# A change to a kernel

A Trainium2 kernel in raw Bass. Each change is traced through the code before it is run; then its result is given, and at the end why.

## The inputs

From the reference program:

~~~python
kernel_name = 'mk_xattn_ffn_d1_seqx_r8_5c8827'
~~~

The reference program's inputs, by name, type and shape:

~~~text
x: float32 [1, 1024, 128]
ctx_1024: float32 [1, 6404, 128]
L0_xattn_w_cq: float32 [128]
L0_xattn_b_cq: float32 []
L0_xattn_w_c: float32 [128]
L0_xattn_b_c: float32 []
L0_xattn_w_q: float32 [128]
L0_xattn_b_q: float32 []
L0_xattn_W_l: float32 [128, 512]
L0_xattn_b_l: float32 [128]
L0_ffn_wr: float32 [128, 8]
L0_ffn_br: float32 [8]
L0_ffn_w1: float32 [8, 128, 512]
L0_ffn_b1: float32 [8, 512]
L0_ffn_w2: float32 [8, 512, 128]
L0_ffn_b2: float32 [8, 128]
~~~

## The kernel

This version passes the check below. Parts that the changes do not touch are left out, as marked.

~~~python
import concourse.bass as bass
from concourse import mybir
from contextlib import ExitStack
# ... lines 4 to 9 stand in the diff
P = 128
def build(nc, x, ctxT, ctx, w_cq, w_c, w_q, b3, wlT, b_l, wr, br, w1, b1, w2, b2, out):
    N, D = x.shape
    Q = ctx.shape[0]
    E, _, F = w1.shape
    T = N // P
    QT = -(-Q // P)
# ... lines 17 to 19 left out
    FC = F // P
    CH = 512
    NCH = -(-Q // CH)
    GR = 2 * CH
    NG = -(-Q // GR)
    TW = GR // P
    TAILP = QP - (NG - 1) * GR
# ... lines 27 to 32 stand in the diff
    def tiles(e):
        return range(e * TW, min((e + 1) * TW, QT))
    es = ExitStack()
    with es:
        def sb(name, shape, dt=F32):
# ... lines 38 to 51 stand in the diff
        S = sb("S", [P, Q])
        Pf = sb("Pf", [P, 3, GR])
        Phl = sb("Phl", [P, 3, 2, GR], F16)
# ... lines 55 to 60 stand in the diff
        st = sb("st", [P, T, 6])
        rstd = sb("rstd", [P, T])
        sc1 = sb("sc1", [P, T])
        sc2 = sb("sc2", [P, T])
        mxp = sb("mxp", [P, NG])
        mx = sb("mx", [P, T])
        negb = sb("negb", [P, T])
# ... lines 68 to 70 left out
        otmp = sb("otmp", [P, D])
# ... lines 72 to 75 left out
        wl = sb("wl", [P, 4, D])
        blr = sb("blr", [1, D])
        Mrow = sb("Mrow", [P, T])
        m1 = sb("m1", [P, 1])
        m2 = sb("m2", [1, 1])
        nM = sb("nM", [P, 1])
        eb = sb("eb", [P, T])
        es1 = sb("es1", [P, 1])
        Bi = sb("Bi", [P, 1])
        q2c = sb("q2c", [P, 1])
# ... lines 86 to 104 stand in the diff
        psO = es.enter_context(nc.psum_tensor("psO", [P, CH], F32))
# ... lines 106 to 111 stand in the diff
        qtail_landed = sem("qtail_landed")
        late_landed = sem("late_landed")
        w1_landed = sem("w1_landed")
        w2_landed = sem("w2_landed")
        out_landed = sem("out_landed")
        consts_ready = sem("consts_ready")
        tail_zeroed = sem("tail_zeroed")
# ... lines 119 to 134 left out
        high_done = sem("high_done")
        low_done = sem("low_done")
        low_pool_done = sem("low_pool_done")
        pv_done = sem("pv_done")
        o_small = sem("o_small")
        o_out = sem("o_out")
        post_pe = sem("post_pe")
# ... lines 142 to 152 stand in the diff
            j0, j1 = n * 8, min(n * 8 + 8, QT)
            return stageN[:, j0 * D:j1 * D].rearrange("p (j d) -> p j d", d=D), j0, j1
        LOW_POOL = (3,)
        LOW_DVE = [e for e in range(NG) if e not in LOW_POOL]
        def wait_low(eng, t, e):
            if e in LOW_POOL:
                eng.wait_ge(low_pool_done, t * len(LOW_POOL) + LOW_POOL.index(e) + 1)
            else:
                eng.wait_ge(low_done, t * len(LOW_DVE) + LOW_DVE.index(e) + 1)
        def piece(e):
            n, w = len(tiles(e)), cols(e, GR)[1] - e * GR
            buf = Phl[:, e % 3, :, :] if e < NG - 1 else Ptail[:, :, :]
            return (buf.rearrange("p a w -> p (a w)"), buf[:, 0, 0:w], buf[:, 1, 0:w],
                    PT[:, 2 * e * TW:2 * e * TW + 2 * n, :])
        @block.sync
        def _(sp):
            sp.dma_start(x_sb[:, :, :], x.rearrange("(t p) d -> p t d", p=P)).then_inc(x_landed, 16)
            for n in range(NG):
                a, b = cols(n, GR)
                sp.dma_start(stageT[:, a:b], ctxT[:, a:b]).then_inc(qT_landed[n], 16)
            for n in range(NG):
                j0, j1 = n * 8, min(n * 8 + 8, QF)
                sp.dma_start(stageN[:, j0 * D:j1 * D].rearrange("p (j d) -> p j d", d=D),
                             ctx[j0 * P:j1 * P, :].rearrange("(j p) d -> p j d", p=P)).then_inc(qn_landed[n], 16)
# ... lines 177 to 188 stand in the diff
                    sp.wait_ge(pv_done, (t - 1) * NG + e + 1)
                else:
                    sp.wait_ge(qn_ready, e + 1)
                src, _, _, dst = piece(e)
                sp.dma_start_transpose(dst, src).then_inc(pT_landed[e], 16)
# ... lines 194 to 204 stand in the diff
            nc.gpsimd.memset(ones[:, :], 1.0).then_inc(consts_ready, 1)
            pool.wait_ge(consts_ready, 2)
            nc.gpsimd.affine_select(out=idf[:, :], in_=idf[:, :], compare_op=ALU.not_equal, fill=1.0, base=0,
# ... lines 208 to 215 stand in the diff
                nc.gpsimd.tensor_tensor(qTl[:, a:b], stageT[:, a:b], qTh[:, a:b],
                                        ALU.subtract).then_inc(qTl_pool_ready, 1)
            for n in range(NG):
                pool.wait_ge(qnh_ready, n + 1)
# ... lines 220 to 231 stand in the diff
                act.dma_start(vecs[:, i:i + 1], v.rearrange("(p o) -> p o", o=1)).then_inc(small_landed, 16)
            act.dma_start(b3s[:, :], b3.rearrange("(p o) -> p o", o=1)).then_inc(small_landed, 16)
# ... lines 234 to 241 stand in the diff
                a, b = cols(n, GR)
                act.wait_ge(qT_landed[n], 16)
                nc.scalar.copy(qTh[:, a:b], stageT[:, a:b]).then_inc(qTh_ready, 1)
            for n in range(NG):
                act.wait_ge(qn_landed[n], 16)
                if n == NG - 1:
                    act.wait_ge(qtail_landed, 16)
                src, j0, j1 = ctx_rows(n)
                nc.scalar.copy(qn[:, j0:j1, 0, :], src).then_inc(qnh_ready, 1)
            def exp_piece(t, e):
# ... lines 252 to 256 left out
                elif not isinstance(t, int):
                    wait_low(act, t - 1, (NG - 1, 4, 5)[e])
                nc.scalar.activation(Pf[:, e % 3, 0:b - a], S[:, a:b], ACT.Exp, bias=negb[:, bass.ds(t, 1)],
                                     accum_out=Lp[:, bass.ds(t * NG + e, 1)]).then_inc(exp_done, 1)
            def high(t, e, has_prev):
                act.wait_ge(exp_done, t * NG + e + 1)
                if e == NG - 1 and has_prev:
# ... lines 264 to 269 stand in the diff
                    act.wait_ge(pT_landed[e + 3], 16 * t)
                _, hi, _, _ = piece(e)
                nc.scalar.copy(hi, Pf[:, e % 3, 0:hi.shape[1]]).then_inc(high_done, 1)
            def step(t, has_prev):
                for e in range(NG):
                    exp_piece(t, e)
                    high(t, e, has_prev)
            step(0, False)
            with act.Fori(1, T) as t:
                step(t, True)
            act.wait_ge(post_dve, 3)
            nc.scalar.activation(eb[:, :], Mrow[:, :], ACT.Exp, bias=nM[:, :],
# ... lines 282 to 296 stand in the diff
            def link(ins):
                chain[0] += 1
                ins.then_inc(dve_chain, 1)
                dve.wait_ge(dve_chain, chain[0])
            def layernorm(src, dst, done, sqrt_sem, sqrt_at, ready_sem):
                for t in range(T):
                    last = nc.vector.bn_stats(out=st[:, t, :], in_=src[:, t, :])
                link(last)
                for t in range(T):
                    last = nc.vector.bn_aggr(out=mv[:, t, :], in_=st[:, t, :])
                link(last)
                nc.vector.tensor_scalar(sc2[:, :], mv[:, :, 1], EPS, None, ALU.add).then_inc(ready_sem, 1)
                dve.wait_ge(sqrt_sem, sqrt_at)
                link(nc.vector.reciprocal(rstd[:, :], sc1[:, :]))
                link(nc.vector.tensor_tensor(sc1[:, :], rstd[:, :], rstd[:, :], ALU.mult))
                link(nc.vector.tensor_tensor(sc1[:, :], sc1[:, :], sc2[:, :], ALU.mult))
                link(nc.vector.tensor_scalar(sc1[:, :], sc1[:, :], -0.5, 1.5, ALU.mult, ALU.add))
                link(nc.vector.tensor_tensor(rstd[:, :], rstd[:, :], sc1[:, :], ALU.mult))
                for t in range(T):
                    nc.vector.tensor_scalar(dst[:, t, :], src[:, t, :], mv[:, t, 0:1], rstd[:, t:t + 1],
                                            ALU.subtract, ALU.mult).then_inc(done, 1)
            dve.wait_ge(x_landed, 16)
            layernorm(x_sb, c_sb, c_ready, sqrt_ready, 1, var_ready)
            dve.wait_ge(small_landed, 16 * NSMALL)
            link(nc.vector.tensor_scalar(vecs16[:, :], vecs[:, 0:2], GS, None, ALU.mult))
            nc.vector.tensor_copy(b3r[:, :], b3s[:, :].broadcast_to([3, T])).then_inc(g_ready, 1)
            for h in range(2):
                a, b = h * CH, (h + 1) * CH
                dve.wait_ge(cT_in_psum, h + 1)
                nc.vector.tensor_copy(cT[:, a:b], psT[h][:, :])
                link(nc.vector.tensor_scalar(g32[:, a:b], psT[h][:, :], vecs16[:, 0:1], vecs16[:, 1:2],
                                             ALU.mult, ALU.add))
                link(nc.vector.tensor_copy(gh[:, a:b], g32[:, a:b]))
                nc.vector.tensor_tensor(gl[:, a:b], g32[:, a:b], gh[:, a:b], ALU.subtract).then_inc(g_ready, 1)
            def low_qT(n):
                a, b = cols(n, GR)
                dve.wait_ge(qTh_ready, n + 1)
                nc.vector.tensor_tensor(qTl[:, a:b], stageT[:, a:b], qTh[:, a:b],
                                        ALU.subtract).then_inc(qTl_ready, 1)
            def scores(u, n, has_prev):
                a, b = cols(n, GR)
                dve.wait_ge(scores_in_psum, u * NG + n + 1)
                if has_prev:
# ... lines 340 to 342 left out
                nc.vector.tensor_scalar(out=S[:, a:b], in0=psS[n % 3][:, 0:b - a], scalar1=1.0 / GS, scalar2=None,
                                        op0=ALU.mult, op1=ALU.max,
                                        accum_out=mxp[:, n:n + 1]).then_inc(scores_out, 1)
            def row_max(u):
                dve.wait_ge(scores_out, (u + 1) * NG)
                nc.vector.tensor_reduce(out=mx[:, bass.ds(u, 1)], in_=mxp[:, :], axis=AX.X,
                                        op=ALU.max).then_inc(max_parts, 1)
                dve.wait_ge(max_parts, u + 1)
                nc.vector.tensor_scalar(negb[:, bass.ds(u, 1)], mx[:, bass.ds(u, 1)], -1.0, LIFT,
                                        ALU.mult, ALU.add).then_inc(negb_ready, 1)
            def low(t, e):
# ... lines 354 to 357 left out
                nc.vector.tensor_tensor(lo, Pf[:, e % 3, 0:hi.shape[1]], hi, ALU.subtract).then_inc(low_done, 1)
            def attended(t, odd):
                nc.vector.tensor_reduce(out=Ls[:, :], in_=Lp[:, bass.ds(t * NG, NG)], axis=AX.X,
                                        op=ALU.add).then_inc(o_small, 1)
# ... lines 362 to 365 left out
                nc.vector.tensor_scalar(otmp[:, :], psA[odd][:, 0:D], Li[:, :], None, ALU.mult).then_inc(o_small, 1)
                dve.wait_ge(o_small, 3 * t + 3)
                nc.vector.scalar_tensor_tensor(out=a_sb[:, bass.ts(t, D)], in0=psA[odd][:, D:2 * D], scalar=Li[:, :],
                                               in1=otmp[:, :], op0=ALU.mult, op1=ALU.add).then_inc(o_out, 1)
            def step(t, odd, has_prev, has_next):
                for e in range(NG):
                    if e == LAG and has_prev:
# ... lines 373 to 385 left out
            step(0, 0, False, True)
            with dve.Fori(1, T - 2, 2) as t:
                step(t, 1, True, True)
                step(t + 1, 0, True, True)
            step(T - 1, 1, True, False)
            attended(T - 1, 1)
            dve.wait_ge(post_pe, 1)
            link(nc.vector.tensor_tensor(Mrow[:, :], mx[:, :], psS[0][:, 0:T], ALU.add))
            nc.vector.tensor_reduce(out=m1[:, :], in_=Mrow[:, :], axis=AX.X, op=ALU.max).then_inc(post_dve, 1)
            dve.wait_ge(post_pe, 2)
            nc.vector.tensor_reduce(out=m2[:, :], in_=psS[1][0:1, 0:P], axis=AX.X, op=ALU.max).then_inc(post_dve, 1)
            dve.wait_ge(post_pe, 3)
            nc.vector.tensor_scalar(nM[:, :], psS[0][:, CH:CH + 1], -1.0, None, ALU.mult).then_inc(post_dve, 1)
            dve.wait_ge(post_pe, 4)
            link(nc.vector.reciprocal(Bi[:, :], psS[1][:, CH:CH + 1]))
            link(nc.vector.tensor_tensor(q2c[:, :], psO[:, 0:1], Bi[:, :], ALU.mult))
            dve.wait_ge(late_landed, 16 * NLATE)
            nc.vector.scalar_tensor_tensor(out=wc2[:, :], in0=wl[:, 3, :], scalar=q2c[:, :], in1=wl[:, 0, :],
                                           op0=ALU.mult, op1=ALU.add).then_inc(post_dve, 1)
            for h in range(2):
                a, b = h * CH, (h + 1) * CH
# ... lines 407 to 417 stand in the diff
                nc.vector.tensor_copy(x2T[:, h * CH:(h + 1) * CH], psT[h][:, :]).then_inc(post_dve, 1)
            dve.wait_ge(post_pe, 11)
            link(nc.vector.tensor_copy(rsc[:, :, :], psO[:, 0:T * E].rearrange("p (t e) -> p t e", e=E)))
# ... lines 421 to 446 stand in the diff
            for t in range(T):
                pe.wait_ge(c_ready, t + 1)
                last = nc.tensor.transpose(psT[t // 4][:, (t % 4) * P:(t % 4 + 1) * P], c_sb[:, t, :], idf[:, :])
                if t % 4 == 3:
                    last.then_inc(cT_in_psum, 1)
            def scores(u, c, has_prev):
                a, b = cols(c, CH)
                n = c // 2
                if c % 2 == 0:
                    if n >= 3:
                        pe.wait_ge(scores_out, u * NG + n - 2)
                    elif has_prev and n == 0:
                        pe.wait_ge(scores_out, u * NG)
                dst = psS[n % 3][:, (c % 2) * CH:(c % 2) * CH + b - a]
                g_h, g_l = gh[:, bass.ts(u, P)], gl[:, bass.ts(u, P)]
                nc.tensor.matmul(dst, g_h, qTh[:, a:b], start=True, stop=False)
                nc.tensor.matmul(dst, g_h, qTl[:, a:b], start=False, stop=False)
                last = nc.tensor.matmul(dst, g_l, qTh[:, a:b], start=False, stop=True)
                if c % 2 == 1 or c == NCH - 1:
                    last.then_inc(scores_in_psum, 1)
            def weighted(t, odd, e, has_prev):
                pe.wait_ge(pT_landed[e], 16 * (t + 1))
                if not has_prev:
                    pe.wait_ge(qn_ready, e + 1)
                if has_prev and e == 0 and (not isinstance(t, int) or t > 1):
                    pe.wait_ge(o_out, t - 1)
                n = len(tiles(e))
                for i, j in enumerate(tiles(e)):
                    nc.tensor.matmul(psA[odd][:, 0:2 * D], PT[:, 2 * e * TW + i, :],
                                     qn[:, j, :, :].rearrange("p a d -> p (a d)"),
                                     start=(j == 0), stop=False, skip_group_check=True)
                    last = nc.tensor.matmul(psA[odd][:, 0:D], PT[:, 2 * e * TW + n + i, :], qn[:, j, 0, :],
                                            start=False, stop=(j == QT - 1), skip_group_check=True)
                last.then_inc(pv_done, 1)
            def step(t, odd, has_prev, has_next):
                for e in range(NG):
# ... lines 483 to 485 left out
                    if e >= LAG:
                        weighted(t, odd, e - LAG, has_prev)
                    elif has_prev:
                        weighted(t - 1, 1 - odd, NG - LAG + e, True)
            pe.wait_ge(g_ready, 3)
            for c in range(NCH):
                if c % 2 == 0 and c // 2 in DVE_LOW:
                    pe.wait_ge(qTl_ready, DVE_LOW.index(c // 2) + 1)
                elif c % 2 == 0:
                    pe.wait_ge(qTl_pool_ready, POOL_LOW.index(c // 2) + 1)
                scores(0, c, False)
            step(0, 0, False, True)
            pe.wait_ge(qn_ready, NG)
            with pe.Fori(1, T - 2, 2) as t:
                step(t, 1, True, True)
                step(t + 1, 0, True, True)
            step(T - 1, 1, True, False)
# ... lines 503 to 505 left out
            nc.tensor.matmul(psS[0][:, 0:T], ones[0:3, :], b3r[:, :], start=True, stop=False, skip_group_check=True)
            for t in range(T):
                last = nc.tensor.matmul(psS[0][:, t:t + 1], cT[:, t * P:(t + 1) * P], vecs[:, 2:3],
                                        start=False, stop=(t == T - 1), skip_group_check=True)
            last.then_inc(post_pe, 1)
            pe.wait_ge(post_dve, 1)
            nc.tensor.transpose(psS[1][0:1, 0:P], m1[:, :], idf[:, :]).then_inc(post_pe, 1)
            pe.wait_ge(post_dve, 2)
            nc.tensor.matmul(psS[0][:, CH:CH + 1], ones[0:1, :], m2[:, :], start=True, stop=True).then_inc(post_pe, 1)
            pe.wait_ge(post_act, 1)
            pe.wait_ge(o_out, T)
            for t in range(T):
                nc.tensor.matmul(psO[:, 0:1], c_sb[:, t, :], eb[:, t:t + 1], start=(t == 0), stop=(t == T - 1))
            nc.tensor.matmul(psS[1][:, CH:CH + 1], ones[:, :], es1[:, :], start=True, stop=True).then_inc(post_pe, 1)
            for t in range(T):
                last = nc.tensor.transpose(psT[t // 4][:, (t % 4) * P:(t % 4 + 1) * P], a_sb[:, t * D:(t + 1) * D],
                                           idf[:, :])
                if t % 4 == 3:
                    last.then_inc(post_pe, 1)
            for h in range(2):
                pe.wait_ge(post_dve, 4 + h + 1)
                for j in range(4):
                    t = 4 * h + j
                    dst = psS[h][:, j * D:(j + 1) * D]
                    r = slice(t * P, (t + 1) * P)
                    nc.tensor.matmul(dst, ones[0:1, :], blr[:, :], start=True, stop=False)
                    nc.tensor.matmul(dst, cT[:, r], wc2[:, :], start=False, stop=False)
                    nc.tensor.matmul(dst, aT[:, r], wl[:, 1, :], start=False, stop=False)
                    last = nc.tensor.matmul(dst, caT[:, r], wl[:, 2, :], start=False, stop=True)
                last.then_inc(post_pe, 1)
            base = 7
            for t in range(T):
                pe.wait_ge(post_dve, base + t + 1)
                last = nc.tensor.transpose(psT[t // 4][:, (t % 4) * P:(t % 4 + 1) * P], x2n[:, t, :], idf[:, :])
                if t % 4 == 3:
                    last.then_inc(post_pe, 1)
            pe.wait_ge(post_dve, base + T + 2)
            for t in range(T):
                dst = psO[:, t * E:(t + 1) * E]
# ... lines 545 to 576 stand in the diff
    from concourse import mybir as _mybir
    from concourse.bass_utils import run_bass_kernel_spmd as _run
    a = {k: _np.asarray(v) for k, v in inputs.items()}
    arrays = {
        "in_x": a["x"][0],
        "in_ctxT": a["ctx_1024"][0].T,
        "in_ctx": a["ctx_1024"][0],
        "in_w_cq": a["L0_xattn_w_cq"],
        "in_w_c": a["L0_xattn_w_c"],
        "in_w_q": a["L0_xattn_w_q"],
        "in_b3": _np.stack([a["L0_xattn_b_cq"], a["L0_xattn_b_c"], a["L0_xattn_b_q"]]),
        "in_wlT": a["L0_xattn_W_l"].T,
        "in_b_l": a["L0_xattn_b_l"],
# ... lines 590 to 596 stand in the diff
    arrays = {k: _np.ascontiguousarray(v) for k, v in arrays.items()}
    nc = _bacc.Bacc("TRN2", target_bir_lowering=False, num_devices=1)
    args = [nc.dram_tensor(k, v.shape, _mybir.dt.from_np(v.dtype), kind="ExternalInput").ap()
            for k, v in arrays.items()]
    args.append(nc.dram_tensor("out_x", arrays["in_x"].shape, _mybir.dt.float32, kind="ExternalOutput").ap())
    build(nc, *args)
    r = _run(nc, [arrays], core_ids=[0])
    return r.results[0]["out_x"][None]
~~~

## The check

Each version is built for the chip and then run in the instruction-level simulator with its race detector on. The run must end, and the outputs must be finite and agree with the reference within bounds. A version can fail by a data race, a semaphore race, a deadlock, NaN or inf, wrong values, a read of memory that it has not written, or a refusal by the build. The simulator fills memory that was never written with NaN and refuses most reads of bytes that still belong to an earlier tile. The race detector takes semaphore waits and drains, with what follows from them, as order. Queue order serves between TensorE's matmuls and transposes, except in the row-tile case below; on another engine it does not order a compute instruction's write after an earlier compute instruction's read, whatever the distance. It also counts as data races, when nothing orders them, two engines on one PSUM bank and 32-partition quadrant, reads included; two matmuls from different row tiles of one tiling mode into one bank and quadrant; and two Pool instructions in which different Q7 cores both read or both write the same 16 partitions, the cores being counted from each operand's start partition. A wait on an engine's compute instruction covers its earlier compute instructions. Most reads of SBUF or PSUM bytes last written under another tensor's name are refused, padding included.

## Change 1, to the kernel above

~~~diff
--- before.py
+++ after.py
@@ -4,6 +4,7 @@
 import math
 F32 = mybir.dt.float32
 F16 = mybir.dt.float16
+I32 = mybir.dt.int32
 ACT = mybir.ActivationFunctionType
 ALU = mybir.AluOpType
 AX = mybir.AxisListType
@@ -27,6 +28,12 @@
     GS = 16.0
     LIFT = 14 * math.log(2.0)
     EPS = 1e-5
+    NB = T + E - 1
+    ROUTE_CONSTS = 17
+    ROW = 2 * D + 1
+    NOWHERE = 1 << 20
+    RING = 3
+    XRE = E * F + (F + D) + (F + D) // 2
     LAG = 4
     def cols(k, size):
         return k * size, min((k + 1) * size, Q)
@@ -38,14 +45,13 @@
             return es.enter_context(nc.sbuf_tensor(name, shape, dt))
         def sem(name):
             return es.enter_context(nc.semaphore(name))
-        x_sb = sb("x_sb", [P, T, D])
         c_sb = sb("c_sb", [P, T, D])
         cT = sb("cT", [P, N])
-        g32 = sb("g32", [P, N])
         gh = sb("gh", [P, N], F16)
         gl = sb("gl", [P, N], F16)
         stageT = sb("stageT", [P, Q])
-        w2f = sb("w2f", [P, E * FC * D])
+        w1p = sb("w1p", [P, 2, E * F], F16)
+        w2p = sb("w2p", [P, 2, E * F], F16)
         qTh = sb("qTh", [P, Q], F16)
         qTl = sb("qTl", [P, Q], F16)
         qn = sb("qn", [P, QT, 2, D], F16)
@@ -55,6 +61,7 @@
         Ptail = sb("Ptail", [P, 2, TAILP], F16)
         PT = sb("PT", [P, 2 * QT, P], F16)
         a_sb = sb("a_sb", [P, N])
+        g32 = a_sb
         idf = sb("idf", [P, P])
         ones = sb("ones", [P, P])
         mv = sb("mv", [P, T, 2])
@@ -86,19 +93,50 @@
         wc2 = sb("wc2", [P, D])
         wrs = sb("wrs", [P, E])
         brs = sb("brs", [1, E])
-        rsc = sb("rsc", [P, T, E])
-        rmx = sb("rmx", [P, T])
+        stageN = PT[:, :, :].rearrange("p j c -> p (j c)").bitcast(F32)
+        x_re = stageT[:, XRE:XRE + N].rearrange("p (t d) -> p t d", d=D)
+        b12 = stageT[:, XRE + N:XRE + N + (F + D) // 2].bitcast(F16)
+        pick = stageT[:, E * F:E * F + E * P // 2].bitcast(F16).rearrange("p (e w) -> p e w", w=P)
+        before = sb("before", [P, P], F16)
+        ones16 = sb("ones16", [P, P], F16)
         iota_e = sb("iota_e", [P, E])
-        cand = sb("cand", [P, T, E])
-        oneh = sb("oneh", [P, T, E])
-        b1s = sb("b1s", [P, E, FC])
-        b2s = sb("b2s", [1, E, D])
+        ints = sb("ints", [P, NB * E], I32)
+        kedge = sb("kedge", [P, E, T])
+        slot_no = sb("slot_no", [P, NB, E])
+        tri = sb("tri", [P, E, E])
+        token = sb("token", [P, T], I32)
+        ids = sb("ids", [P, RING], I32)
+        aT, caT = S[:, 0:N], S[:, N:2 * N]
+        at = [0]
+        def carve(n, dt=F32):
+            at[0] += n
+            return S[:, at[0] - n:at[0]].bitcast(dt) if dt != F32 else S[:, at[0] - n:at[0]]
+        xblk = carve(RING * D).rearrange("p (r d) -> p r d", d=D)
+        rest = carve(NB * (D + 1)).rearrange("p (b w) -> p b w", w=D + 1)
+        hf = carve(RING * F).rearrange("p (r f) -> p r f", f=F)
+        more = carve(E * T).rearrange("p (a b) -> p a b", b=T)
+        rank = carve(T * E).rearrange("p (a b) -> p a b", b=E)
+        rsc = carve(T * E).rearrange("p (a b) -> p a b", b=E)
+        cand = carve(T * E).rearrange("p (a b) -> p a b", b=E)
+        past = carve(NB * E).rearrange("p (a b) -> p a b", b=E)
+        oneh = carve(T * E // 2, F16).rearrange("p (a b) -> p a b", b=E)
+        nblk, sblk, eblk = carve(E), carve(E), carve(E)
+        posf, rmx, bexpf = carve(T), carve(T), carve(NB)
+        pos, bexp = carve(T, I32), carve(NB, I32)
+        empty = Phl[:, 2, :, :].rearrange("p a w -> p (a w)").bitcast(F32)[:, 0:ROW]
+        Pc = Phl[:, :, :, :].rearrange("p r a w -> p (r a w)")
+        hp = Pc[:, 0:RING * 2 * F].rearrange("p (r a f) -> p r a f", r=RING, a=2)
+        xTp = Pc[:, RING * 2 * F:RING * 2 * F + RING * 2 * P].rearrange("p (r a w) -> p r a w", r=RING, a=2)
+        pay = Pf[:, :, :].rearrange("p r w -> p (r w)")[:, 0:T * ROW].rearrange("p (t w) -> p t w", w=ROW)
+        x2n = pay[:, :, 0:D]
+        x1 = pay[:, :, D:2 * D]
         stageN = PT[:, :, :].rearrange("p j c -> p (j c)").bitcast(F32)
-        aT, caT = S[:, 0:N], S[:, N:2 * N]
-        hT = S[:, 2 * N:2 * N + 2 * FC * CH].rearrange("p (a f n) -> p a f n", a=2, f=FC)
-        x1 = Pf[:, 0, :].rearrange("p (t d) -> p t d", d=D)
-        x2n = Pf[:, 1, :].rearrange("p (t d) -> p t d", d=D)
-        x2T = Pf[:, 2, :]
+        x2T = stageN[:, 0:N]
+        yf = stageT[:, 0:RING * D].rearrange("p (r d) -> p r d", d=D)
+        yt = stageT[:, RING * D:2 * RING * D].rearrange("p (r d) -> p r d", d=D)
+        x_sb = Pf[:, 0, :].rearrange("p (t d) -> p t d", d=D)
+        b12f = stageT[0:40, E * F:E * F + F + D]
+        b12t = stageT[0:40, E * F + F + D:E * F + F + D + (F + D) // 2].bitcast(F16)
         psS = [es.enter_context(nc.psum_tensor(f"psS{i}", [P, GR], F32)) for i in range(3)]
         psX = es.enter_context(nc.psum_tensor("psX", [P, CH], F32))
         psT = [psS[2][:, 0:CH], psS[2][:, CH:GR], psX]
@@ -106,6 +144,7 @@
         psA = [psO, psX]
         bankS = [psS[0][:, 0:CH], psS[0][:, CH:GR], psS[1][:, 0:CH], psS[1][:, CH:GR]]
         x_landed = sem("x_landed")
+        x_re_landed = sem("x_re_landed")
         small_landed = sem("small_landed")
         qT_landed = [sem(f"qT_landed{n}") for n in range(NG)]
         qn_landed = [sem(f"qn_landed{n}") for n in range(NG)]
@@ -142,11 +181,36 @@
         post_dve = sem("post_dve")
         post_act = sem("post_act")
         dve_chain = sem("dve_chain")
+        route_consts = sem("route_consts")
+        w_high = sem("w_high")
+        w_low = sem("w_low")
+        b12_landed = sem("b12_landed")
+        b12_ready = sem("b12_ready")
+        empty_ready = sem("empty_ready")
+        slots_emptied = sem("slots_emptied")
+        tokens_ready = sem("tokens_ready")
+        route_ready = sem("route_ready")
+        experts_ready = sem("experts_ready")
+        pos_ready = sem("pos_ready")
+        rows_sent = sem("rows_sent")
+        x_blk_landed = [sem(f"x_blk_landed{i}") for i in range(RING)]
+        rest_landed = sem("rest_landed")
+        xT_in_psum = sem("xT_in_psum")
+        xT_high = sem("xT_high")
+        xT_low = sem("xT_low")
         h_in_psum = sem("h_in_psum")
         gelu_done = sem("gelu_done")
+        h_high = sem("h_high")
+        h_low = sem("h_low")
         y_in_psum = sem("y_in_psum")
-        y_added = sem("y_added")
+        y_part = sem("y_part")
+        y_ready = sem("y_ready")
+        y_landed = [sem(f"y_landed{i}") for i in range(RING)]
+        xs = nc.dram_tensor("rows_by_expert", [NB * P, ROW], F32).ap()
         block = es.enter_context(nc.Block())
+        psH = [psS[i][:, 0:CH] for i in range(RING)]
+        psY = [psS[i][:, CH:CH + 2 * D] for i in range(RING)]
+        psXT = [psX, psO, psX]
         POOL_LOW = (3, 5)
         DVE_LOW = [n for n in range(NG) if n not in POOL_LOW]
         def ctx_rows(n):
@@ -177,12 +241,17 @@
             sp.wait_ge(tail_zeroed, 1)
             sp.dma_start(stageN[0:QTAIL, QF * D:QT * D], ctx[QF * P:Q, :]).then_inc(qtail_landed, 16)
             sp.dma_start(wl[:, :, :], wlT.rearrange("(k p) o -> p k o", p=P)).then_inc(late_landed, 16)
+            sp.wait_ge(empty_ready, 2)
+            sp.dma_start(xs.rearrange("(k p) w -> p k w", p=P),
+                         empty[:, :].unsqueeze(1).broadcast_to([P, NB, ROW])).then_inc(slots_emptied, 16)
             sp.wait_ge(qTl_ready, len(DVE_LOW))
             sp.wait_ge(qTl_pool_ready, len(POOL_LOW))
             sp.dma_start(stageT[:, 0:E * F].rearrange("p (e f) -> p e f", f=F),
                          w1.rearrange("e h f -> h e f")).then_inc(w1_landed, 16)
-            sp.dma_start(w2f[:, :].rearrange("p (e k d) -> p e k d", k=FC, d=D),
-                         w2.rearrange("e (k p) d -> p e k d", p=P)).then_inc(w2_landed, 16)
+            sp.dma_start(x_re, x.rearrange("(t p) d -> p t d", p=P)).then_inc(x_re_landed, 16)
+            for r in (0, 32):
+                sp.dma_start(b12f[r:r + E, 0:F], b1).then_inc(b12_landed, 16)
+                sp.dma_start(b12f[r:r + E, F:F + D], b2).then_inc(b12_landed, 16)
             def transpose(t, e, has_prev):
                 wait_low(sp, t, e)
                 if has_prev:
@@ -194,11 +263,22 @@
             for t in range(T):
                 for e in range(NG):
                     transpose(t, e, t > 0)
-            sp.wait_ge(y_added, 2 * E * 4 + 1)
-            sp.dma_start(out.rearrange("(t p) d -> p t d", p=P), x1[:, :, :]).then_inc(out_landed, 16)
-            sp.wait_ge(out_landed, 16)
+                if t == T // 2 - 1:
+                    sp.wait_ge(w_low, T // 2)
+                    sp.dma_start(stageT[:, 0:E * F].rearrange("p (e k d) -> p e k d", k=FC, d=D),
+                                 w2.rearrange("e (k p) d -> p e k d", p=P)).then_inc(w2_landed, 16)
+            sp.wait_ge(rows_sent, 16 * T)
+            for i in range(RING):
+                sp.dma_start(xblk[:, i, :], xs[i * P:(i + 1) * P, 0:D]).then_inc(x_blk_landed[i], 16)
+            sp.dma_start(rest[:, :, :],
+                         xs.rearrange("(b p) w -> p b w", p=P)[:, :, D:ROW]).then_inc(rest_landed, 16)
+            with sp.Fori(0, NB // RING - 1) as k:
+                for i in range(RING):
+                    sp.wait_ge(xT_in_psum, k * RING + i + 1)
+                    sp.dma_start(xblk[:, i, :],
+                                 xs[bass.ds((k * RING + RING + i) * P, P), 0:D]).then_inc(x_blk_landed[i], 16)
         NSMALL = 6
-        NLATE = 4
+        NLATE = 2
         @block.gpsimd
         def _(pool):
             nc.gpsimd.memset(idf[:, :], 0.0).then_inc(consts_ready, 1)
@@ -208,8 +288,10 @@
                                     pattern=[[-1, P]], channel_multiplier=1).then_inc(consts_ready, 1)
             nc.gpsimd.memset(stageN[:, QF * D:QT * D], 0.0).then_inc(tail_zeroed, 1)
             nc.gpsimd.memset(Ptail[:, :, :], 0.0).then_inc(consts_ready, 1)
-            for e in range(E):
-                nc.gpsimd.memset(iota_e[:, e:e + 1], float(e)).then_inc(consts_ready, 1)
+            nc.gpsimd.memset(empty[:, :], 0.0).then_inc(empty_ready, 1)
+            pool.wait_ge(empty_ready, 1)
+            nc.gpsimd.iota(empty[:, 2 * D:ROW].bitcast(I32), pattern=[[0, 1]], base=NOWHERE,
+                           channel_multiplier=0).then_inc(empty_ready, 1)
             for n in POOL_LOW:
                 a, b = cols(n, GR)
                 pool.wait_ge(qTh_ready, n + 1)
@@ -220,12 +302,69 @@
                 src, j0, j1 = ctx_rows(n)
                 nc.gpsimd.tensor_tensor(qn[:, j0:j1, 1, :], src, qn[:, j0:j1, 0, :],
                                         ALU.subtract).then_inc(qn_ready, 1)
-            with pool.Fori(0, T) as t:
+            step = [0]
+            def then(ins):
+                step[0] += 1
+                ins.then_inc(route_consts, 1)
+                pool.wait_ge(route_consts, step[0])
+            def numbers(dst, n, pattern, base=0):
+                then(nc.gpsimd.iota(ints[:, 0:n], pattern=pattern, base=base, channel_multiplier=0))
+                then(nc.gpsimd.tensor_copy(dst, ints[:, 0:n]))
+            numbers(iota_e[:, :], E, [[1, E]])
+            numbers(kedge[:, :, :].rearrange("p e k -> p (e k)"), E * T, [[0, E], [P, T]])
+            numbers(slot_no[:, :, :].rearrange("p b e -> p (b e)"), NB * E, [[1, NB], [0, E]])
+            then(nc.gpsimd.memset(tri[:, :, :], 1.0))
+            then(nc.gpsimd.affine_select(out=tri[:, :, :], in_=tri[:, :, :], compare_op=ALU.is_gt, fill=0.0, base=0,
+                                         pattern=[[1, E], [-1, E]], channel_multiplier=0))
+            then(nc.gpsimd.memset(ones16[:, :], 1.0))
+            then(nc.gpsimd.affine_select(out=before[:, :], in_=ones16[:, :], compare_op=ALU.is_gt, fill=0.0, base=0,
+                                         pattern=[[1, P]], channel_multiplier=-1))
+            then(nc.gpsimd.iota(token[:, :], pattern=[[P, T]], base=0, channel_multiplier=1))
+            pool.wait_ge(b12_landed, 64)
+            then(nc.gpsimd.memset(b12[:, :], 0.0))
+            then(nc.gpsimd.tensor_copy(b12[0:E, :], b12f[0:E, :]))
+            then(nc.gpsimd.tensor_copy(b12t[32:32 + E, :], b12f[32:32 + E, :]))
+            nc.gpsimd.tensor_tensor(b12[32:32 + E, :], b12f[32:32 + E, :], b12t[32:32 + E, :],
+                                    ALU.subtract).then_inc(b12_ready, 1)
+            pool.wait_ge(b12_ready, 1)
+            then(nc.gpsimd.memset(pick[:, :, :], 0.0))
+            for r in (0, 32):
+                then(nc.gpsimd.affine_select(out=pick[:, :, :], in_=pick[:, :, :], compare_op=ALU.not_equal, fill=1.0,
+                                             base=-r, pattern=[[-1, E], [0, P]], channel_multiplier=1))
+            WC = E * F // (T // 2)
+            def beside(t, first, parts, landed):
+                at = pool.snap((t - first) * WC, min_val=0, max_val=E * F - WC)
                 for e in LOW_POOL:
                     pool.wait_ge(high_done, t * NG + e + 1)
                     _, hi, lo, _ = piece(e)
                     nc.gpsimd.tensor_tensor(lo, Pf[:, e % 3, 0:hi.shape[1]], hi,
                                             ALU.subtract).then_inc(low_pool_done, 1)
+                src = stageT[:, bass.ds(at, WC)]
+                pool.wait_ge(landed, 16)
+                nc.gpsimd.tensor_copy(parts[:, 0, bass.ds(at, WC)], src).then_inc(w_high, 1)
+                pool.wait_ge(w_high, t + 1)
+                nc.gpsimd.tensor_tensor(parts[:, 1, bass.ds(at, WC)], src,
+                                        parts[:, 0, bass.ds(at, WC)], ALU.subtract).then_inc(w_low, 1)
+            with pool.Fori(0, T // 2) as t:
+                beside(t, 0, w1p, w1_landed)
+            with pool.Fori(T // 2, T) as t:
+                beside(t, T // 2, w2p, w2_landed)
+            pool.wait_ge(post_dve, 15)
+            nc.gpsimd.tensor_copy(pay[:, :, 2 * D:ROW].bitcast(I32), token[:, :].unsqueeze(2)).then_inc(tokens_ready, 1)
+            pool.wait_ge(tokens_ready, 1)
+            pool.wait_ge(slots_emptied, 16)
+            pool.wait_ge(pos_ready, 1)
+            for t in range(T):
+                pool.indirect_dma_start(out=xs, out_offset=bass.IndirectOffsetOnAxis(ap=pos[:, t:t + 1], axis=0),
+                                        in_=pay[:, t, :], in_offset=None).then_inc(rows_sent, 16)
+            for b in range(NB):
+                i = b % RING
+                pool.wait_ge(y_ready, b + 1)
+                pool.indirect_dma_start(out=out, out_offset=bass.IndirectOffsetOnAxis(ap=ids[:, i:i + 1], axis=0),
+                                        in_=yf[:, i, :], in_offset=None, bounds_check=N - 1,
+                                        oob_is_err=False).then_inc(y_landed[i], 16)
+            for i in range(RING):
+                pool.wait_ge(y_landed[i], 16 * (NB // RING))
         @block.scalar
         def _(act):
             for i, v in enumerate((w_cq, w_q, w_c)):
@@ -234,8 +373,6 @@
             act.dma_start(blr[:, :], b_l.rearrange("(o d) -> o d", o=1)).then_inc(small_landed, 16)
             act.dma_start(brs[:, :], br.rearrange("(o d) -> o d", o=1)).then_inc(small_landed, 16)
             act.dma_start(wrs[:, :], wr).then_inc(late_landed, 16)
-            act.dma_start(b2s[:, :, :], b2.rearrange("(o e) d -> o e d", o=1)).then_inc(late_landed, 16)
-            act.dma_start(b1s[:, :, :], b1.rearrange("p (e k) -> p e k", k=FC)).then_inc(late_landed, 16)
             act.wait_ge(var_ready, 1)
             nc.scalar.activation(sc1[:, :], sc2[:, :], ACT.Sqrt).then_inc(sqrt_ready, 1)
             for n in range(NG):
@@ -264,6 +401,8 @@
                     act.wait_ge(pT_landed[e], 16 * t)
                 elif e == NG - 1:
                     act.wait_ge(consts_ready, 4)
+                elif e == 2 and not has_prev:
+                    act.wait_ge(slots_emptied, 16)
                 elif e >= 3:
                     act.wait_ge(pT_landed[e - 3], 16 * (t + 1))
                 elif has_prev:
@@ -282,15 +421,28 @@
                                  accum_out=es1[:, :]).then_inc(post_act, 1)
             act.wait_ge(post_dve, 7)
             nc.scalar.activation(sc1[:, :], sc2[:, :], ACT.Sqrt).then_inc(post_act, 1)
-            act.wait_ge(late_landed, 16 * NLATE)
-            for i in range(2 * E):
-                e, h = i // 2, i % 2
-                for f in range(FC):
-                    act.wait_ge(h_in_psum, i * FC + f + 1)
-                    if i >= 2 and f == 0:
-                        act.wait_ge(y_in_psum, (i - 1) * 4)
-                    nc.scalar.activation(hT[:, i % 2, f, :], bankS[f], ACT.Gelu,
-                                         bias=b1s[:, e, f:f + 1]).then_inc(gelu_done, 1)
+            def x_high(b, i):
+                act.wait_ge(xT_in_psum, b + 1)
+                if not isinstance(b, int) or b >= RING:
+                    act.wait_ge(h_in_psum, b - RING + 1)
+                nc.scalar.copy(xTp[:, i, 0, :], psXT[i][:, 0:P]).then_inc(xT_high, 1)
+            def hidden(b, i):
+                act.wait_ge(h_in_psum, b + 1)
+                if not isinstance(b, int) or b >= RING:
+                    act.wait_ge(h_low, b - RING + 1)
+                    act.wait_ge(y_in_psum, b - RING + 1)
+                nc.scalar.activation(hf[:, i, :], psH[i], ACT.Gelu).then_inc(gelu_done, 1)
+                act.wait_ge(gelu_done, b + 1)
+                nc.scalar.copy(hp[:, i, 0, :], hf[:, i, :]).then_inc(h_high, 1)
+            for i in range(RING):
+                x_high(i, i)
+            hidden(0, 0)
+            hidden(1, 1)
+            with act.Fori(0, NB // RING - 1) as k:
+                for i in range(RING):
+                    x_high(k * RING + RING + i, i)
+                    hidden(k * RING + 2 + i, (2 + i) % RING)
+            hidden(NB - 1, (NB - 1) % RING)
         @block.vector
         def _(dve):
             chain = [0]
@@ -407,11 +559,12 @@
                 dve.wait_ge(post_pe, 5 + h)
                 link(nc.vector.tensor_copy(aT[:, a:b], psT[h][:, :]))
                 nc.vector.tensor_tensor(caT[:, a:b], aT[:, a:b], cT[:, a:b], ALU.mult).then_inc(post_dve, 1)
+            dve.wait_ge(x_re_landed, 16)
             for h in range(2):
                 dve.wait_ge(post_pe, 7 + h)
                 link(nc.vector.tensor_tensor(x1[:, 4 * h:4 * h + 4, :],
                                              psS[h][:, 0:CH].rearrange("p (t d) -> p t d", d=D),
-                                             x_sb[:, 4 * h:4 * h + 4, :], ALU.add))
+                                             x_re[:, 4 * h:4 * h + 4, :], ALU.add))
             layernorm(x1, x2n, post_dve, post_act, 2, post_dve)
             for h in range(2):
                 dve.wait_ge(post_pe, 9 + h)
@@ -421,26 +574,64 @@
             link(nc.vector.tensor_reduce(out=rmx[:, :], in_=rsc[:, :, :], axis=AX.X, op=ALU.max))
             link(nc.vector.tensor_tensor(cand[:, :, :], rsc[:, :, :],
                                          rmx[:, :].unsqueeze(2).broadcast_to([P, T, E]), ALU.is_lt))
-            dve.wait_ge(consts_ready, 4 + E)
+            dve.wait_ge(route_consts, ROUTE_CONSTS)
             iob = iota_e[:, :].unsqueeze(1).broadcast_to([P, T, E])
             link(nc.vector.tensor_scalar(cand[:, :, :], cand[:, :, :], float(E), None, ALU.mult))
             link(nc.vector.tensor_tensor(cand[:, :, :], cand[:, :, :], iob, ALU.add))
             link(nc.vector.tensor_reduce(out=rmx[:, :], in_=cand[:, :, :], axis=AX.X, op=ALU.min))
-            link(nc.vector.tensor_tensor(oneh[:, :, :], iob,
-                                         rmx[:, :].unsqueeze(2).broadcast_to([P, T, E]), ALU.is_equal))
-            nadd = 0
-            for i in range(2 * E):
-                e, h = i // 2, i % 2
-                dve.wait_ge(y_in_psum, 4 * i + 4)
-                for j in range(4):
-                    t = 4 * h + j
-                    if i >= 2:
-                        dve.wait_ge(y_added, 4 * (i - 2) + j + 1)
-                    nc.vector.scalar_tensor_tensor(out=x1[:, t, :], in0=psT[i % 2][:, j * D:(j + 1) * D],
-                                                   scalar=oneh[:, t, e:e + 1], in1=x1[:, t, :],
-                                                   op0=ALU.mult, op1=ALU.add).then_inc(y_added, 1)
-            dve.wait_ge(y_added, 8 * E)
-            nc.vector.tensor_copy(sc1[:, 0:1], sc2[:, 0:1]).then_inc(y_added, 1)
+            nc.vector.tensor_tensor(oneh[:, :, :], iob, rmx[:, :].unsqueeze(2).broadcast_to([P, T, E]),
+                                    ALU.is_equal).then_inc(post_dve, 1)
+            dve.wait_ge(post_pe, 12)
+            link(nc.vector.tensor_tensor(more[:, :, :], psS[1][:, 0:E].unsqueeze(2).broadcast_to([P, E, T]),
+                                         kedge[:, :, :], ALU.is_gt))
+            link(nc.vector.tensor_reduce(out=nblk[:, :], in_=more[:, :, :], axis=AX.X, op=ALU.add))
+            link(nc.vector.tensor_tensor(more[:, :, :], tri[:, :, :],
+                                         nblk[:, :].unsqueeze(1).broadcast_to([P, E, E]), ALU.mult))
+            link(nc.vector.tensor_reduce(out=sblk[:, :], in_=more[:, :, :], axis=AX.X, op=ALU.add))
+            link(nc.vector.tensor_tensor(eblk[:, :], sblk[:, :], nblk[:, :], ALU.add))
+            link(nc.vector.tensor_scalar(sblk[:, :], sblk[:, :], float(P), None, ALU.mult))
+            link(nc.vector.tensor_tensor(rank[:, :, :], psS[0][:, 0:T * E].rearrange("p (t e) -> p t e", e=E),
+                                         sblk[:, :].unsqueeze(1).broadcast_to([P, T, E]), ALU.add))
+            link(nc.vector.tensor_tensor(rank[:, :, :], rank[:, :, :], oneh[:, :, :], ALU.mult))
+            link(nc.vector.tensor_reduce(out=posf[:, :], in_=rank[:, :, :], axis=AX.X, op=ALU.add))
+            nc.vector.tensor_copy(pos[:, :], posf[:, :]).then_inc(pos_ready, 1)
+            link(nc.vector.tensor_tensor(past[:, :, :], eblk[:, :].unsqueeze(1).broadcast_to([P, NB, E]),
+                                         slot_no[:, :, :], ALU.is_le))
+            link(nc.vector.tensor_reduce(out=bexpf[:, :], in_=past[:, :, :], axis=AX.X, op=ALU.add))
+            nc.vector.tensor_scalar(bexp[:, :], bexpf[:, :], float(E - 1), None, ALU.min).then_inc(experts_ready, 1)
+            def x_low(b, i):
+                dve.wait_ge(xT_high, b + 1)
+                nc.vector.tensor_tensor(xTp[:, i, 1, :], psXT[i][:, 0:P], xTp[:, i, 0, :],
+                                        ALU.subtract).then_inc(xT_low, 1)
+            def hidden_low(b, i):
+                dve.wait_ge(h_high, b + 1)
+                nc.vector.tensor_tensor(hp[:, i, 1, :], hf[:, i, :], hp[:, i, 0, :], ALU.subtract).then_inc(h_low, 1)
+            def finish(b, i):
+                dve.wait_ge(y_in_psum, b + 1)
+                nc.vector.tensor_tensor(yt[:, i, :], psY[i][:, 0:D], rest[:, bass.ds(b, 1), 0:D], ALU.add)\
+                    .then_inc(y_part, 1)
+                dve.wait_ge(y_part, b + 1)
+                nc.vector.tensor_copy(ids[:, i:i + 1], rest[:, bass.ds(b, 1), D:D + 1].bitcast(I32))
+                nc.vector.tensor_tensor(yf[:, i, :], psY[i][:, D:2 * D], yt[:, i, :], ALU.add).then_inc(y_ready, 1)
+            for i in range(RING):
+                x_low(i, i)
+            hidden_low(0, 0)
+            hidden_low(1, 1)
+            dve.wait_ge(rest_landed, 16)
+            for i in range(RING):
+                x_low(RING + i, i)
+                hidden_low(2 + i, (2 + i) % RING)
+                finish(i, i)
+            with dve.Fori(1, NB // RING - 1) as k:
+                for i in range(RING):
+                    x_low(k * RING + RING + i, i)
+                    hidden_low(k * RING + 2 + i, (2 + i) % RING)
+                    dve.wait_ge(y_landed[i], 16 * k)
+                    finish(k * RING + i, i)
+            hidden_low(NB - 1, (NB - 1) % RING)
+            for b in range(NB - RING, NB):
+                dve.wait_ge(y_landed[b % RING], 16 * (b // RING))
+                finish(b, b % RING)
         @block.tensor
         def _(pe):
             pe.wait_ge(consts_ready, 3)
@@ -545,32 +736,74 @@
                 nc.tensor.matmul(dst, ones[0:1, :], brs[:, :], start=True, stop=False)
                 last = nc.tensor.matmul(dst, x2T[:, t * P:(t + 1) * P], wrs[:, :], start=False, stop=True)
             last.then_inc(post_pe, 1)
-            def down(i):
-                e, h = i // 2, i % 2
-                pe.wait_ge(gelu_done, (i + 1) * FC)
-                if i >= 2:
-                    pe.wait_ge(y_added, 4 * (i - 1))
-                for j in range(4):
-                    dst = psT[i % 2][:, j * D:(j + 1) * D]
-                    nc.tensor.matmul(dst, ones[0:1, :], b2s[:, e, :], start=True, stop=False)
-                    for f in range(FC):
-                        last = nc.tensor.matmul(dst, hT[:, i % 2, f, j * P:(j + 1) * P],
-                                                w2f[:, (e * FC + f) * D:(e * FC + f + 1) * D],
-                                                start=False, stop=(f == FC - 1))
-                    last.then_inc(y_in_psum, 1)
-            pe.wait_ge(w1_landed, 16)
-            for i in range(2 * E):
-                e, h = i // 2, i % 2
+            pe.wait_ge(post_dve, 18)
+            nc.tensor.matmul(psS[0][:, 0:T * E], before[:, :], oneh[:, :, :].rearrange("p t e -> p (t e)"),
+                             start=True, stop=False, skip_group_check=True)
+            for t in range(T - 1):
+                nc.tensor.matmul(psS[0][:, (t + 1) * E:T * E], ones16[:, :],
+                                 oneh[:, t, :].unsqueeze(1).broadcast_to([P, T - 1 - t, E]),
+                                 start=False, stop=(t == T - 2), skip_group_check=True)
+            for t in range(T):
+                last = nc.tensor.matmul(psS[1][:, 0:E], ones16[:, :], oneh[:, t, :], start=(t == 0), stop=(t == T - 1))
+            last.then_inc(post_pe, 1)
+            def turn(b, i):
+                pe.wait_ge(x_blk_landed[i], 16 * (b // RING + 1) if isinstance(b, int) else 16 * (b[0] + 1))
+                n = b if isinstance(b, int) else b[0] * RING + b[1]
+                if not isinstance(b, int) or n >= 2:
+                    pe.wait_ge(xT_low, n - 1 if i != 1 else n - 2) if not (isinstance(n, int) and n < 3 and i == 1) else None
+                nc.tensor.transpose(psXT[i][:, 0:P], xblk[:, i, :], idf[:, :]).then_inc(xT_in_psum, 1)
+            def expert(b):
+                return pe.value_load(bexp[0:1, bass.ds(b, 1)], min_val=0, max_val=E - 1)
+            def up(b, i, fresh):
+                e = expert(b)
+                pe.wait_ge(xT_low, b + 1)
+                if not fresh:
+                    pe.wait_ge(gelu_done, b - RING + 1)
+                pe.wait_ge(b12_ready, 1)
                 for f in range(FC):
-                    if i >= 1:
-                        pe.wait_ge(gelu_done, (i - 1) * FC + f + 1)
-                    nc.tensor.matmul(bankS[f], stageT[:, e * F + f * P:e * F + (f + 1) * P],
-                                     x2T[:, h * CH:(h + 1) * CH], start=True, stop=True).then_inc(h_in_psum, 1)
-                if i == 1:
-                    pe.wait_ge(w2_landed, 16)
-                if i >= 1:
-                    down(i - 1)
-            down(2 * E - 1)
+                    dst = psH[i][:, f * P:(f + 1) * P]
+                    w_h, w_l = (w1p[:, a, bass.ds(e * F + f * P, P)] for a in range(2))
+                    nc.tensor.matmul(dst, w_h, xTp[:, i, 0, :], start=True, stop=False)
+                    nc.tensor.matmul(dst, w_h, xTp[:, i, 1, :], start=False, stop=False)
+                    nc.tensor.matmul(dst, w_l, xTp[:, i, 0, :], start=False, stop=False)
+                    last = nc.tensor.matmul(dst, b12[:, f * P:(f + 1) * P],
+                                            pick[:, bass.ds(e, 1), :].rearrange("p o w -> p (o w)"),
+                                            start=False, stop=True)
+                last.then_inc(h_in_psum, 1)
+            def down(b, i, fresh):
+                e = expert(b)
+                pe.wait_ge(h_low, b + 1)
+                if not fresh:
+                    pe.wait_ge(y_ready, b - RING + 1)
+                for f in range(FC):
+                    nc.tensor.matmul(psY[i].rearrange("p (a d) -> p a d", a=2), hp[:, i, 0, f * P:(f + 1) * P],
+                                     w2p[:, :, bass.ds(e * F + f * P, P)],
+                                     start=(f == 0), stop=False, skip_group_check=True)
+                    nc.tensor.matmul(psY[i][:, 0:D], hp[:, i, 1, f * P:(f + 1) * P],
+                                     w2p[:, 0, bass.ds(e * F + f * P, P)],
+                                     start=False, stop=False, skip_group_check=True)
+                nc.tensor.matmul(psY[i][:, 0:D], pick[:, bass.ds(e, 1), :].rearrange("p o w -> p (o w)"),
+                                 b12[:, F:F + D], start=False, stop=True, skip_group_check=True).then_inc(y_in_psum, 1)
+            pe.wait_ge(b12_ready, 1)
+            pe.wait_ge(route_consts, ROUTE_CONSTS)
+            pe.wait_ge(w_low, T)
+            for i in range(RING):
+                turn(i, i)
+            pe.wait_ge(experts_ready, 1)
+            up(0, 0, True)
+            up(1, 1, True)
+            for i in range(RING):
+                turn(RING + i, i)
+                up(2 + i, (2 + i) % RING, i == 0)
+                down(i, i, True)
+            with pe.Fori(1, NB // RING - 1) as k:
+                for i in range(RING):
+                    turn((k + 1, i), i)
+                    up(k * RING + 2 + i, (2 + i) % RING, False)
+                    down(k * RING + i, i, False)
+            up(NB - 1, (NB - 1) % RING, False)
+            for b in range(NB - RING, NB):
+                down(b, b % RING, False)
 def kernel(**inputs):
     import numpy as _np
     import concourse.bacc as _bacc
@@ -590,7 +823,7 @@
         "in_wr": a["L0_ffn_wr"],
         "in_br": a["L0_ffn_br"],
         "in_w1": a["L0_ffn_w1"],
-        "in_b1": a["L0_ffn_b1"].reshape(8, 4, 128).transpose(2, 0, 1).reshape(128, 32),
+        "in_b1": a["L0_ffn_b1"],
         "in_w2": a["L0_ffn_w2"],
         "in_b2": a["L0_ffn_b2"],
     }
~~~

### Trace

1. Hunks in the diff's order:
- Constants: `NB = T + E - 1`, `ROW`, `RING = 3`, `XRE`, `NOWHERE`, `ROUTE_CONSTS = 17`.
- SBUF: `x_sb` becomes a view of `Pf`, `g32` of `a_sb`. `w1p`, `w2p` replace `w2f`. Views are carved from `S`, `stageT`, `Phl`, `Pf`.
- New semaphores, a DRAM tensor `xs`, and `psH`, `psY`, `psXT = [psX, psO, psX]`.
- SP: empties `xs`, loads x again, biases and w2, then the x blocks in a ring of 3.
- Pool: routing constants, weight splits in the attention loop, scatters to `xs` and to `out`.
- ACT: `slots_emptied` wait, `x_high`, `hidden`.
- DVE: ranks, positions, experts, `x_low`, `hidden_low`, `finish`.
- PE: rank matmuls, `turn`, `up`, `down`. Host: b1 keeps its shape.

2. Sizes. The views fit D = 128, N = 1024, T = 8, E = 8, F = 512, FC = 4. `(NG-1, 4, 5)` with slots mod 3 gives NG = 7, hence Q > 6144. NB = 15, ROW = 257. `carve` sums 384 + 1935 + 1536 + 4·64 + 120 + 32 + 24 + 31 + 23 = 4341 columns, inside S. In stageT, pick is 4096..4608, b12f 4096..4736, b12t 4736..5056, x_re 5056..6080, b12 6080..6400. The inputs list gives ctx_1024 6404 rows, so Q = 6404 and that last bound holds; some allocations are not in the printed lines, so the space total cannot be closed exactly.

3. Do the aliases of early buffers clash? `x_sb` in Pf slot 0 is read by DVE in `layernorm`. exp(0,0) needs negb, which comes later on DVE, so those reads are finished. `g32` is last read by the `gl` op, which increments `g_ready`. PE waits for `g_ready` 3 before scores, and DVE writes `a_sb` only after PE's results. Both close.

4. `empty` in Phl slot 2: `sp.wait_ge(empty_ready, 2)` comes before the DMA reads it, and ACT's high(0,2) takes `act.wait_ge(slots_emptied, 16)`. This closes.

5. Pool constants. `numbers` three times gives 6, tri 8, ones16/before 10, token 11, b12 memset and two copies 14, pick memset and two selects 17. This agrees with ROUTE_CONSTS. The operands at partition 32 are served by core 0 by the stated counting, while the memset of b12 served partition 32 with core 2. Each `then` waits, and `pool.wait_ge(b12_ready, 1)` follows the last op. The Trainium skill's GPSIMD page asks for just such a completion wait. pick overwrites b12f only after that wait.

6. Weight splits. Pool trips t = 0..3 cover 0..4095 in chunks of 1024. SP loads w2 over stageT after `w_low` 4, so every w1 read is done. Trips 4..7 wait for `w2_landed`. At t = 4 the low piece for e = 3 is made before that wait, and SP's w2 load waits on nothing from t = 4. No cycle appears.

7. Routing. `post_dve` counts 3, 4, 6, then 7 (variance), 15 (x2n), 17 (x2T), 18 (oneh). PE waits 18 and Pool 15, which is consistent. `before[p,m]` is 1 for p < m. The broadcasts add earlier tiles. nblk is the ceiling of count/128, and tri gives the exclusive sum. Blocks number at most 15. Positions reach Pool through `pos_ready`. SP reads xs after `rows_sent` 128, the full count of eight DMAs, so partial counts do no harm.

8. The PSUM ring for transposed blocks. Block n goes to slot i = n % 3. The banks are i = 0: psX, i = 1: psO, i = 2: psX. PE writes with `nc.tensor.transpose(psXT[i][:, 0:P], ...)`. ACT reads psXT in `x_high`. DVE reads it in `x_low`, whose end increments `xT_low`. Since DVE waits `xT_high` first, `xT_low` = m means blocks 0..m-1 are out of PSUM.
The wait is `pe.wait_ge(xT_low, n - 1 if i != 1 else n - 2)`. Does it protect each bank?
- i = 1: the last user of psO is n-3, needing n-2. It waits n-2. Closed.
- i = 2: the last user of psX is n-2, needing n-1. It waits n-1. For n = 2 that is 1, block 0 out. Closed.
- i = 0: the last user of psX is n-1 (slot 2), needing n. It waits only n-1. For n = 3 this is `xT_low` ≥ 2, blocks 0 and 1, while block 2 is still in psX.

9. Could another wait order turn(3) after block 2's readers? PE's order is turn 0, 1, 2, `experts_ready`, up(0) with `xT_low` 1, up(1) with `xT_low` 2, then turn(3). up(2), which would wait `xT_low` 3, stands after turn(3). `x_blk_landed[0]` ≥ 32 comes from an SP load that waited only for `xT_in_psum` ≥ 1. `experts_ready` precedes every x_low on DVE. `w_low` and `b12_ready` come from Pool. None covers x_high(2) or x_low(2).

10. A middle trip, k = 2: turn(9) waits `xT_low` 8, and block 8 is in psX. The previous PE items were up(7), which waits `xT_low` 8, and down(5), which waits `h_low` 6 and `y_ready` 3. On DVE, hidden_low(5) and finish(2) both precede x_low(8). The same hole recurs. In the last trip, k = 3, turn(12) waits 11 while block 11 is in psX.

11. What follows at the overlap: turn(3) writes psX[:, 0:128] in all four quadrants while ACT copies from or DVE subtracts out of the same bytes. The Trainium skill's PSUM page says the hardware neither arbitrates nor stalls when two engines touch one bank and quadrant. It asks for a semaphore guard by bank and quadrant. The race rule counts an unordered pair like this whatever its timing. If turn(3) came early enough, block 2 would also get block 3's values, but the unordered access stands before any output comparison.

12. The remaining ring. xTp slots are guarded by `h_in_psum` b-2, psH by `gelu_done` b-2, hf and hp by `h_low` and `y_in_psum` b-2, and psY by `y_ready` b-2. ids and yf are guarded by `y_landed[i]` 16k, one DMA per slot in flight. xblk reloads wait for `xT_in_psum` of the old block. Every consumer's wait has a producer that runs before it: x_high(3) needs turn(3) and up(0), hidden(2) needs up(2), finish(0) needs down(0). No deadlock is seen.

13. Build questions: `psS[0][:, (t+1)*E:T*E]` is flat while its moving operand is three-dimensional, and `ids[:, i:i + 1]` takes a three-dimensional input. Element counts agree, and the Trainium skill does not say more about the shape rule.

14. Weighing: the psX reuse at turn(3), with `xT_low` one short for i = 0, is unordered on every schedule. A build refusal over shapes or space is only possible. The forecast is a data race on psX between PE's transpose of block 3 and the ACT/DVE reads of block 2.

Verdict before the run: it fails with a data race (chance of passing: 5 in 100).

### Result

The version failed with a data race.

~~~text
PsumBankConflict: PSUM bank conflict (core 0): PE WRITE(psX) and the earlier DVE READ(psX) both use PSUM bank 6, partitions 0-31, and nothing orders them: the earlier instruction is DVE instruction #265 and engine PE is only synchronized with DVE instructions through #264.
Prior Instruction I-1269 : DVE TensorTensor wait:S[xT_high]>=3 out=[dt.float16@Phl_set+3712:[[6144, 128], [1, 128]]] in=[dt.float32@psX_set:[[512, 128], [1, 128]], dt.float16@Phl_set+3584:[[6144, 128], [1, 128]]] op=AluOpType.subtract  update:S[xT_low]++1
Current Instruction I-2413 :  PE Matmult wait:S[xT_low]>=2 out=[dt.float32@psX_set:[[512, 128], [1, 128]]] in=[dt.float32@idf_set:[[128, 128], [1, 128]], dt.float32@S_set:[[6404, 128], [1, 128]]] start_tensor_calc=True stop_tensor_calc=True is_transpose=True tile_size=(128, 128) tile_position=(0, 0)  update:S[xT_in_psum]++1
~~~

## Trying a fix

Step 8 found it: for `i` = 0 the wait is one short. I-2413 is `turn(3)`, waiting `xT_low` >= 2; I-1269, DVE #265, is `x_low` of block 2, whose increment makes `xT_low` 3. Both use `psX`, bank 6.

~~~diff
--- before.py
+++ after.py
@@ -751,5 +751,5 @@
                 n = b if isinstance(b, int) else b[0] * RING + b[1]
                 if not isinstance(b, int) or n >= 2:
-                    pe.wait_ge(xT_low, n - 1 if i != 1 else n - 2) if not (isinstance(n, int) and n < 3 and i == 1) else None
+                    pe.wait_ge(xT_low, n - (0, 2, 1)[i])
                 nc.tensor.transpose(psXT[i][:, 0:P], xblk[:, i, :], idf[:, :]).then_inc(xT_in_psum, 1)
             def expert(b):
~~~

Slot 0 now waits for `xT_low` >= n, so both readers of block n-1 have left `psX`; slots 1 and 2 keep their sufficient counts. `x_low(n - 1)` needs only `turn(n - 1)` and earlier expert work, all ahead of `turn(n)` on PE, so no cycle appears. No memory is added. The remaining risk is a fault behind this one, in the dynamic expert slices, the scatters or the final values; passing is more likely than not. Chance of passing: 77 in 100.

The patched version passed the check.

The run confirms that the longer wait for slot 0 removes the race and that build, routing and values pass; the patched version was not run on a chip. The patch cures the fault without needless order: slots 1 and 2 keep their counts. It gives up only the overlap of a slot 0 transpose with the previous block's readers.

## Why change 1 failed

The rule is in the message and on the Trainium skill's PSUM page: two engines on one bank and quadrant need an order. The page says that the hardware does not arbitrate, raises `PSUM_COLLISION` and returns wrong data to colliding readers. A chip is exposed whenever the two overlap. Not run on a chip.

Before the change nothing used `psX` after attention: the old expert code wrote `psT[i % 2]`, never `psT[2]`, and `o_out` guarded the attention use.

The trace in hindsight. The forecast of the trace was right. Steps 8 and 9 decided it, and both hold.

Recounted: the carve sum is 4341. For turn(9) the wait is 8 where 9 is needed, and for turn(12) it is 11 where 12 is needed.

Step 2 took Q = 6404 from the inputs list and left the space total open. The message prints a row of 6404 for `S_set`, and `S` is `[P, Q]`, so b12's end at 6400 fits. The build went through, which settles the space total and step 13's shape doubts for this version. Step 12's finding of no deadlock, and the closures of steps 3 to 7, are borne out in the simulator by the patched version, which differs from the failing one only in the `xT_low` wait of `turn`.

To carry over. When a ring of slots maps onto fewer PSUM banks unevenly, as `[psX, psO, psX]` does, work out for each slot how many blocks ago its bank was last used and compare that distance with the wait. Include the wrap from the last slot back to the first.
